# First full kernel: top-25 neighbour max-pool, linear layer, residual and layer norm, with raw semaphores across five engines

A Trainium2 kernel in raw Bass, reviewed for correctness before it was run.

## The reference

~~~python
import numpy as np
import jax
import jax.numpy as jnp
def _softmax(x, axis=-1):
    return jax.nn.softmax(x, axis=axis)
def _gelu(x):
    return jax.nn.gelu(x, approximate=True)
def _silu(x):
    return jax.nn.silu(x)
def _sigmoid(x):
    return jax.nn.sigmoid(x)
def _layernorm(x, axis=-1, eps=1e-5):
    m = jnp.mean(x, axis=axis, keepdims=True)
    v = jnp.var(x, axis=axis, keepdims=True)
    return (x - m) / jnp.sqrt(v + eps)
def _scatter_add(tgt, idx, src, axis=0):
    return tgt.at[idx].add(src)
def _segment_sum(src, seg, n):
    return jax.ops.segment_sum(src, seg, n)
kernel_name = 'mk_adj_resnorm_d1_adj_256_44df92'
def setup_inputs(seed: int = 0):
    np.random.seed(seed)
    _w = jnp.asarray
    def _rec_inputs():
        import jax
        import jax.numpy as jnp
        _gk = jax.random.key(seed)
        x = -0.0005146 + 1 * jax.random.normal(jax.random.fold_in(_gk, 1), (8, 2048, 256), jnp.float32)
        _w = (1.0 + jnp.arange(2048, dtype=jnp.float32)) ** -0.5
        _w = _w / _w.mean()
        _pij = jnp.clip(0.015625 * _w[:, None] * _w[None, :], 0.0, 1.0)
        _a = jax.random.uniform(jax.random.fold_in(_gk, 2), (8, 2048, 2048)) < _pij
        adj = _a.astype(jnp.int32)
        return x, adj
    x, adj = _rec_inputs()
    def _L0_gnn_setup():
        import jax, jax.numpy as jnp
        import numpy as np
        B, N, C, OUT, S = (4, 2048, 256, 256, 25)
        DENSITY = 0.008
        key = jax.random.key(seed)
        kA, kX, kW = jax.random.split(key, 3)
        A = jax.random.bernoulli(kA, DENSITY, (B, N, N)).astype(jnp.int32)
        X = jax.random.normal(kX, (B, N, C), dtype=jnp.float32)
        W = jax.random.normal(kW, (2 * C, OUT), dtype=jnp.float32) * np.float32(1.0 / np.sqrt(2 * C))
        b = jnp.zeros((OUT,), dtype=jnp.float32)
        return {'A': A, 'X': X, 'W': W, 'b': b}
    _L0_gnn_all = _L0_gnn_setup()
    _L0_gnn_in = {k: v for k, v in _L0_gnn_all.items() if k in ('W', 'b', )}
    del _L0_gnn_all
    return {
        "x": x,
        "adj": adj,
        "L0_gnn_W": _L0_gnn_in["W"],
        "L0_gnn_b": _L0_gnn_in["b"],
    }
def reference(x, adj, L0_gnn_W, L0_gnn_b):
    import jax
    import jax.numpy as jnp
    def _L0_gnn_ref(A, X, W, b):
        import jax, jax.numpy as jnp
        import numpy as np
        B, N, C, OUT, S = (4, 2048, 256, 256, 25)
        DENSITY = 0.008
        mask = A != 0
        neg_inf = jnp.float32(-jnp.inf)
        pri = -jnp.arange(N, dtype=jnp.float32)
        scores = jnp.where(mask, pri, neg_inf)
        vals, idx = jax.lax.top_k(scores, S)
        valid = vals > neg_inf
        feats = jax.vmap(lambda x, i: x[i])(X, idx)
        feats = jnp.where(valid[..., None], feats, neg_inf)
        agg = feats.max(axis=2)
        degree = mask.sum(axis=-1)
        agg = jnp.where((degree <= S)[..., None], jnp.maximum(agg, 0.0), agg)
        h = jnp.concatenate([X, agg], axis=-1)
        out = jax.nn.relu(jnp.einsum('bnf,fo->bno', h, W) + b)
        return out
    x = _layernorm(x + _L0_gnn_ref(adj, x, L0_gnn_W, L0_gnn_b), axis=-1)
    return x
_drawn_inputs = setup_inputs
def setup_inputs(seed=0):
    import zlib
    import numpy as np
    out = dict(_drawn_inputs(seed))
    spreads = {'L0_gnn_b': (0.0, 0.1)}
    factors = {}
    for name, (base, spread) in spreads.items():
        noise = np.random.default_rng([zlib.crc32(name.encode()), seed]).standard_normal(out[name].shape)
        drawn = base * np.exp(spread * noise) if base else spread * noise
        out[name] = jnp.asarray(drawn.astype(out[name].dtype))
    for name, factor in factors.items():
        out[name] = (out[name] * factor).astype(out[name].dtype)
    return out
~~~

## The kernel

A first version; none has passed the check yet.

The kernel finds each node's first 25 neighbours by packing the adjacency row into 8-bit words on TensorE. VectorE then ranks the nonzero words, expands the best 26 of them and ranks their bits. GpSimd gathers the chosen feature rows, VectorE takes their maximum, and TensorE applies the layer in fp32 with the bias as a K=1 matmul. Residual and layer norm follow. Two tile slots and per-engine loops over tile pairs let mask work for pair j+1 overlap the layer and normalization of pair j.

~~~python
from contextlib import ExitStack
import concourse.bass as bass
from concourse import mybir
P = 128
S = 25
WORD = 8
TOP = 32
WORDS_KEPT = S + 1
CAND = WORDS_KEPT * WORD
EPS = 1e-5
BIG = 3.4028234663852886e38
ALU = mybir.AluOpType
ACT = mybir.ActivationFunctionType
AX = mybir.AxisListType
BF16 = mybir.dt.bfloat16
F32 = mybir.dt.float32
I32 = mybir.dt.int32
def build(nc, x, adj, w, bias, out):
    B, N, C = x.shape
    OUT = w.shape[1]
    TILES = B * N // P
    PER_GRAPH = N // P
    CHUNKS = N // P
    NW = N // WORD
    WPC = P // WORD
    CT = C // P
    KT = w.shape[0] // P
    assert TILES % 2 == 0 and PER_GRAPH % 2 == 0 and KT == 2 * CT
    OFF = N + WORD
    x_rows = x.rearrange("b n c -> (b n) c")
    x_tiles = x.rearrange("b (t p) c -> (b t) p c", p=P)
    adj_tiles = adj.rearrange("b (t p) m -> (b t) p m", p=P)
    out_tiles = out.rearrange("b (t p) c -> (b t) p c", p=P)
    with ExitStack() as ctx:
        def sb(name, shape, dt):
            return ctx.enter_context(nc.sbuf_tensor(name, shape, dt))
        def ps(name, shape, dt):
            return ctx.enter_context(nc.psum_tensor(name, shape, dt))
        def sem(name):
            return ctx.enter_context(nc.semaphore(name))
        ident_b = sb("ident_b", [P, P], BF16)
        ident_f = sb("ident_f", [P, P], F32)
        pack_f = sb("pack_f", [P, WPC], F32)
        pack_tmp = sb("pack_tmp", [P, WPC, WORD], F32)
        pack = sb("pack", [P, WPC], BF16)
        word_rank = sb("word_rank", [P, NW], F32)
        bit_of = sb("bit_of", [P, WORDS_KEPT, WORD], I32)
        behind = sb("behind", [P, WORDS_KEPT, WORD], F32)
        row_base = sb("row_base", [P, TILES // 2], F32)
        ones_row = sb("ones_row", [1, P], F32)
        w_sb = sb("w_sb", [P, KT, OUT], F32)
        b_row = sb("b_row", [1, OUT], F32)
        eps_col = sb("eps_col", [P, 1], F32)
        adj_sb = sb("adj_sb", [P, 2, N], I32)
        x_sb = sb("x_sb", [P, 2, C], F32)
        sign = sb("sign", [P, 2, N], BF16)
        mask_t = sb("mask_t", [P, 2, N], BF16)
        got = sb("got", [P, 2, S, C], F32)
        index = sb("index", [P, 2, TOP], I32)
        low = sb("low", [P, 2], F32)
        high = sb("high", [P, 2], F32)
        h_t = sb("h_t", [P, 2, KT * P], F32)
        y = sb("y", [P, 2, OUT], F32)
        shift = sb("shift", [P, 2], F32)
        rstd = sb("rstd", [P, 2], F32)
        std = sb("std", [P, 2], F32)
        stat = sb("stat", [P, 2, 2], F32)
        result = sb("result", [P, 2, OUT], F32)
        agg = sb("agg", [P, 2, C], F32)
        ranked = sb("ranked", [P, NW], F32)
        key = sb("key", [P, NW], F32)
        word_top = sb("word_top", [P, TOP], F32)
        word_int = sb("word_int", [P, WORDS_KEPT], I32)
        word_at = sb("word_at", [P, WORDS_KEPT], I32)
        bits_on = sb("bits_on", [P, WORDS_KEPT, WORD], I32)
        score = sb("score", [P, WORDS_KEPT, WORD], F32)
        cand = sb("cand", [P, CAND], F32)
        top = sb("top", [P, TOP], F32)
        first = sb("first", [P, 1], F32)
        fill = sb("fill", [P, S], F32)
        chosen = sb("chosen", [P, S], F32)
        agg_raw = sb("agg_raw", [P, C], F32)
        halves = sb("halves", [P, 6], F32)
        turned_ps = ps("turned_ps", [P, N], BF16)
        bits_ps = ps("bits_ps", [P, 2, 512], F32)
        ht_ps = ps("ht_ps", [P, KT * P], F32)
        layer_ps = ps("layer_ps", [P, 512], F32)
        const_pool = sem("const_pool")
        const_vec = sem("const_vec")
        weights_in = sem("weights_in")
        adj_in = [sem(f"adj_in{i}") for i in range(2)]
        x_in = [sem(f"x_in{i}") for i in range(2)]
        sign_ready = sem("sign_ready")
        turned = sem("turned")
        mask_ready = sem("mask_ready")
        bits_ready = sem("bits_ready")
        bits_used = sem("bits_used")
        index_ready = sem("index_ready")
        gathering = sem("gathering")
        gathered = [sem(f"gathered{i}") for i in range(2)]
        got_used = sem("got_used")
        agg_ready = sem("agg_ready")
        ht_ready = sem("ht_ready")
        ht_moved = sem("ht_moved")
        layer_ready = sem("layer_ready")
        y_ready = sem("y_ready")
        stat_ready = sem("stat_ready")
        std_ready = sem("std_ready")
        scale_ready = sem("scale_ready")
        result_ready = sem("result_ready")
        stored = [sem(f"stored{i}") for i in range(2)]
        vec = sem("vec")
        block = ctx.enter_context(nc.Block())
        PAIRS = TILES // 2
        @block.sync
        def _(sp):
            sp.dma_start(w_sb[:], w.rearrange("(k p) o -> p k o", p=P)).then_inc(weights_in, 16)
            sp.dma_start(b_row[:], bias.rearrange("(a o) -> a o", a=1)).then_inc(weights_in, 16)
            def load_adj(t, i):
                sp.dma_start(adj_sb[:, i, :], adj_tiles[t]).then_inc(adj_in[i], 16)
            def load_x(t, i):
                sp.dma_start(x_sb[:, i, :], x_tiles[t]).then_inc(x_in[i], 16)
            def store(t, i):
                sp.dma_start(out_tiles[t], result[:, i, :]).then_inc(stored[i], 16)
            for i in range(2):
                load_adj(i, i)
                load_x(i, i)
            with sp.Fori(0, PAIRS - 1) as j:
                for i in range(2):
                    sp.wait_ge(sign_ready, 2 * j + i + 1)
                    load_adj(2 * j + (i + 2), i)
                for i in range(2):
                    sp.wait_ge(y_ready, 2 * j + i + 1)
                    load_x(2 * j + (i + 2), i)
                    sp.wait_ge(result_ready, 2 * j + i + 1)
                    store(2 * j + i, i)
            for i in range(2):
                sp.wait_ge(result_ready, TILES - 1 + i)
                store(TILES - 2 + i, i)
            for i in range(2):
                sp.wait_ge(stored[i], 16 * PAIRS)
        CONST_POOL = 8 + WORD + 2 + WORD
        @block.gpsimd
        def _(pool):
            pool.memset(ident_b[:], 0.0).then_inc(const_pool, 1)
            pool.memset(ident_f[:], 0.0).then_inc(const_pool, 1)
            pool.memset(pack_tmp[:], 0.0).then_inc(const_pool, 1)
            pool.memset(ones_row[:], 1.0).then_inc(const_pool, 1)
            pool.memset(eps_col[:], EPS).then_inc(const_pool, 1)
            pool.iota(word_rank[:], pattern=[[-256, NW]], base=256 * NW, channel_multiplier=0,
                      allow_small_or_imprecise_dtypes=True).then_inc(const_pool, 1)
            pool.iota(behind[:], pattern=[[0, WORDS_KEPT], [-1, WORD]], base=WORD, channel_multiplier=0,
                      allow_small_or_imprecise_dtypes=True).then_inc(const_pool, 1)
            pool.iota(row_base[:].rearrange("p (b h) -> p b h", b=B), pattern=[[N, B], [0, PER_GRAPH // 2]],
                      base=OFF, channel_multiplier=0,
                      allow_small_or_imprecise_dtypes=True).then_inc(const_pool, 1)
            for c in range(WORD):
                pool.memset(bit_of[:, :, c], 1 << (WORD - 1 - c)).then_inc(const_pool, 1)
            pool.wait_ge(const_pool, 8 + WORD)
            for m in (ident_b, ident_f):
                pool.affine_select(out=m[:], in_=m[:], compare_op=ALU.not_equal, fill=1.0, base=0,
                                   pattern=[[-1, P]], channel_multiplier=1).then_inc(const_pool, 1)
            for c in range(WORD):
                pool.affine_select(out=pack_tmp[:, :, c], in_=pack_tmp[:, :, c], compare_op=ALU.not_equal,
                                   fill=float(1 << (WORD - 1 - c)), base=-c, pattern=[[-WORD, WPC]],
                                   channel_multiplier=1).then_inc(const_pool, 1)
            def gather(i):
                for k in range(S):
                    pool.indirect_dma_start(
                        out=got[:, i, k, :], out_offset=None, in_=x_rows,
                        in_offset=bass.IndirectOffsetOnAxis(ap=index[:, i, k:k + 1], axis=0),
                    ).then_inc(gathered[i], 16)
            for i in range(2):
                pool.wait_ge(index_ready, i + 1)
                gather(i)
            with pool.Fori(1, PAIRS) as j:
                for i in range(2):
                    pool.wait_ge(index_ready, 2 * j + i + 1)
                    pool.wait_ge(got_used, 2 * j + i - 1)
                    pool.sem_inc(gathering, 1)
                    gather(i)
        @block.scalar
        def _(act):
            def make_mask(j, i):
                act.wait_ge(adj_in[i], 16 * (j + 1))
                act.activation(sign[:, i, :], adj_sb[:, i, :], ACT.Sign).then_inc(sign_ready, 1)
            def move_mask(j, i):
                act.wait_ge(turned, 2 * j + i + 1)
                act.activation(mask_t[:, i, :], turned_ps[:], ACT.Square).then_inc(mask_ready, 1)
            def move_h(j, i):
                act.wait_ge(ht_ready, 2 * j + i + 1)
                act.activation(h_t[:, i, :], ht_ps[:], ACT.Copy).then_inc(ht_moved, 1)
            def take_std(j, i):
                act.wait_ge(stat_ready, 2 * j + i + 1)
                act.activation(std[:, i:i + 1], stat[:, i, 1:2], ACT.Sqrt,
                               bias=eps_col[:]).then_inc(std_ready, 1)
            def normalize(j, i, stored_before):
                act.wait_ge(scale_ready, 2 * j + i + 1)
                if stored_before:
                    act.wait_ge(stored[i], 16 * j)
                act.activation(result[:, i, :], y[:, i, :], ACT.Identity, bias=shift[:, i:i + 1],
                               scale=rstd[:, i:i + 1]).then_inc(result_ready, 1)
            act.wait_ge(const_pool, 8 + WORD)
            for i in range(2):
                make_mask(0, i)
                move_mask(0, i)
            for i in range(2):
                make_mask(1, i)
                move_mask(1, i)
                move_h(0, i)
                take_std(0, i)
                normalize(0, i, False)
            with act.Fori(1, PAIRS - 1) as j:
                for i in range(2):
                    make_mask(j + 1, i)
                    move_mask(j + 1, i)
                    move_h(j, i)
                    take_std(j, i)
                    normalize(j, i, True)
            for i in range(2):
                move_h(PAIRS - 1, i)
                take_std(PAIRS - 1, i)
                normalize(PAIRS - 1, i, True)
        @block.tensor
        def _(pe):
            def turn_mask(j, i, before):
                pe.wait_ge(sign_ready, 2 * j + i + 1)
                if before:
                    pe.wait_ge(mask_ready, 2 * j + i)
                for c in range(CHUNKS):
                    mm = pe.transpose(turned_ps[:, c * P:(c + 1) * P], sign[:, i, c * P:(c + 1) * P], ident_b[:])
                mm.then_inc(turned, 1)
            def pack_words(j, i, before):
                pe.wait_ge(mask_ready, 2 * j + i + 1)
                if before:
                    pe.wait_ge(bits_used, 2 * j + i - 1)
                for c in range(CHUNKS):
                    mm = pe.matmul(bits_ps[:, i, c * WPC:(c + 1) * WPC], mask_t[:, i, c * P:(c + 1) * P],
                                   pack[:], start=True, stop=True)
                mm.then_inc(bits_ready, 1)
            def turn_h(j, i, before):
                pe.wait_ge(x_in[i], 16 * (j + 1))
                if before:
                    pe.wait_ge(ht_moved, 2 * j + i)
                pe.wait_ge(agg_ready, 2 * j + i + 1)
                for c in range(CT):
                    pe.transpose(ht_ps[:, c * P:(c + 1) * P], x_sb[:, i, c * P:(c + 1) * P], ident_f[:])
                for c in range(CT):
                    mm = pe.transpose(ht_ps[:, (CT + c) * P:(CT + c + 1) * P], agg[:, i, c * P:(c + 1) * P],
                                      ident_f[:])
                mm.then_inc(ht_ready, 1)
            def layer(j, i, before):
                if before:
                    pe.wait_ge(y_ready, 2 * j + i)
                pe.matmul(layer_ps[:, 0:OUT], ones_row[:], b_row[:], start=True, stop=False)
                pe.wait_ge(ht_moved, 2 * j + i + 1)
                for k in range(KT):
                    mm = pe.matmul(layer_ps[:, 0:OUT], h_t[:, i, k * P:(k + 1) * P], w_sb[:, k, :],
                                   start=False, stop=(k == KT - 1))
                mm.then_inc(layer_ready, 1)
            pe.wait_ge(const_pool, CONST_POOL)
            pe.wait_ge(const_vec, 2)
            pe.wait_ge(weights_in, 32)
            for i in range(2):
                turn_mask(0, i, i > 0)
                pack_words(0, i, False)
            for i in range(2):
                turn_mask(1, i, True)
                pack_words(1, i, True)
                turn_h(0, i, i > 0)
                layer(0, i, i > 0)
            with pe.Fori(1, PAIRS - 1) as j:
                for i in range(2):
                    turn_mask(j + 1, i, True)
                    pack_words(j + 1, i, True)
                    turn_h(j, i, True)
                    layer(j, i, True)
            for i in range(2):
                turn_h(PAIRS - 1, i, True)
                layer(PAIRS - 1, i, True)
        @block.vector
        def _(dve):
            dve.wait_ge(const_pool, CONST_POOL)
            dve.tensor_reduce(pack_f[:], pack_tmp[:], AX.X, ALU.add).then_inc(const_vec, 1)
            dve.wait_ge(const_vec, 1)
            dve.tensor_copy(pack[:], pack_f[:]).then_inc(const_vec, 1)
            links = [0]
            def link(ins):
                ins.then_inc(vec, 1)
                links[0] += 1
                dve.wait_ge(vec, links[0])
            def restart():
                dve.sem_clear(vec)
                links[0] = 0
            def top_of(values, best):
                for r in range(0, TOP, 8):
                    link(dve.max(best[:, r:r + 8], values))
                    if r + 8 < TOP:
                        link(dve.match_replace(values, best[:, r:r + 8], values, 0.0))
            def find(j, i):
                dve.wait_ge(bits_ready, 2 * j + i + 1)
                link(dve.scalar_tensor_tensor(ranked[:], bits_ps[:, i, 0:NW], 0.0, word_rank[:], ALU.is_gt, ALU.mult))
                link(dve.tensor_tensor(key[:], ranked[:], bits_ps[:, i, 0:NW], ALU.add))
                dve.engine_nop().then_inc(bits_used, 1)
                top_of(key[:], word_top)
                link(dve.tensor_copy(word_int[:], word_top[:, 0:WORDS_KEPT]))
                link(dve.tensor_scalar(word_at[:], word_int[:], 8, 3, ALU.logical_shift_right,
                                       ALU.logical_shift_left))
                link(dve.tensor_tensor(bits_on[:], word_int[:, :, None].to_broadcast([P, WORDS_KEPT, WORD]),
                                       bit_of[:], ALU.bitwise_and))
                link(dve.tensor_tensor(score[:], word_at[:, :, None].to_broadcast([P, WORDS_KEPT, WORD]),
                                       behind[:], ALU.add))
                link(dve.scalar_tensor_tensor(cand[:], bits_on[:].rearrange("p a b -> p (a b)"), 0.0,
                                              score[:].rearrange("p a b -> p (a b)"), ALU.is_gt, ALU.mult))
                top_of(cand[:], top)
                dve.tensor_scalar(low[:, i:i + 1], top[:, S:S + 1], 0.0, -BIG, ALU.is_gt, ALU.mult)
                dve.tensor_scalar(high[:, i:i + 1], top[:, 0:1], 0.0, BIG, ALU.is_gt, ALU.mult)
                link(dve.tensor_scalar_max(first[:], top[:, 0:1], float(WORD + 1)))
                link(dve.tensor_scalar(fill[:], top[:, 0:S], 0.0, first[:], ALU.is_equal, ALU.mult))
                link(dve.tensor_tensor(chosen[:], fill[:], top[:, 0:S], ALU.add))
                base = row_base[:, bass.ds(j, 1)]
                dve.tensor_scalar(index[:, i, 0:S], chosen[:], -1.0, base, ALU.mult, ALU.add).then_inc(index_ready, 1)
            def reduce(j, i, before):
                dve.wait_ge(gathered[i], 16 * S * (j + 1))
                dve.tensor_reduce(agg_raw[:], got[:, i, :, :].rearrange("p k c -> p c k"), AX.X,
                                  ALU.max).then_inc(got_used, 1)
                dve.wait_ge(got_used, 2 * j + i + 1)
                if before:
                    dve.wait_ge(ht_ready, 2 * j + i - 1)
                dve.tensor_scalar(agg[:, i, :], agg_raw[:], low[:, i:i + 1], high[:, i:i + 1],
                                  ALU.max, ALU.min).then_inc(agg_ready, 1)
            def finish(j, i, before):
                dve.wait_ge(layer_ready, 2 * j + i + 1)
                if before:
                    dve.wait_ge(result_ready, 2 * j + i - 1)
                dve.scalar_tensor_tensor(y[:, i, :], layer_ps[:, 0:OUT], 0.0, x_sb[:, i, :], ALU.max,
                                         ALU.add).then_inc(y_ready, 1)
                dve.wait_ge(y_ready, 2 * j + i + 1)
                link(dve.bn_stats(halves[:], y[:, i, :]))
                dve.bn_aggr(stat[:, i, :], halves[:]).then_inc(stat_ready, 1)
                dve.wait_ge(std_ready, 2 * j + i + 1)
                link(dve.reciprocal(rstd[:, i:i + 1], std[:, i:i + 1]))
                dve.scalar_tensor_tensor(shift[:, i:i + 1], stat[:, i, 0:1], -1.0, rstd[:, i:i + 1],
                                         ALU.mult, ALU.mult).then_inc(scale_ready, 1)
            def pair(j, before):
                find(j + 1, 0)
                reduce(j, 1, before)
                finish(j, 0, before)
                find(j + 1, 1)
                reduce(j + 1, 0, True)
                finish(j, 1, before)
            find(0, 0)
            find(0, 1)
            reduce(0, 0, False)
            pair(0, False)
            restart()
            with dve.Fori(1, PAIRS - 1) as j:
                pair(j, True)
                restart()
            reduce(PAIRS - 1, 1, True)
            finish(PAIRS - 1, 0, True)
            finish(PAIRS - 1, 1, True)
_INS = ["x", "adj", "L0_gnn_W", "L0_gnn_b"]
def kernel(**inputs):
    import numpy as np
    import concourse.bacc as bacc
    from concourse.bass_utils import run_bass_kernel_spmd
    nc = bacc.Bacc("TRN2", target_bir_lowering=False, num_devices=1)
    arrays, args = {}, []
    for name in _INS:
        a = np.ascontiguousarray(inputs[name])
        arrays[f"in_{name}"] = a
        args.append(nc.dram_tensor(f"in_{name}", a.shape, mybir.dt.from_np(a.dtype), kind="ExternalInput").ap())
    out = nc.dram_tensor("out", inputs["x"].shape, F32, kind="ExternalOutput").ap()
    build(nc, *args, out)
    return run_bass_kernel_spmd(nc, [arrays], core_ids=[0]).results[0]["out"]
~~~

## The check

The check is the build for the chip, then a run in the instruction-level simulator with its race detector on. The run must end, and the outputs must be finite and agree with the reference within bounds. The ways it can end:

A. it passes
B. a data race: two accesses to the same memory (SBUF, PSUM or DRAM) that nothing orders, a PSUM bank conflict among them
C. a semaphore race: a wait that different increments can meet, or an increment or clear that is not ordered with a wait and can change what the wait sees
D. deadlock or hang: instructions wait on each other for ever, whether the build finds the cycle, the simulator stops, or the run times out
E. NaN or inf turns up in an output or on the way
F. wrong values: finite, but they differ from the reference by more than the check allows
G. a read of memory that was never written or still holds another tile's data, or an access out of bounds
H. the build refuses the kernel: no space, an operand or instruction that the hardware rules do not allow, or a check of the builder such as low-precision accumulation
I. the chip stops the program with an error

## The review, before the run

The sizes are TILES=128, PAIRS=64, NW=256, WPC=16 and KT=4. Below, t = 2j+i.

**Constants.** Pool adds 5+3+8=16 to `const_pool`, waits for 16, then adds 2+8. `CONST_POOL` is 26. ACT needs only `eps_col` and waits for 16. `pack[p,w]` is 2^(7-p%8) where p//8=w, which is exact in bf16.

**Selection arithmetic.**
- `key` is 256(256-w)+bits, at most 65791, so fp32 is exact.
- `word_at` is (key>>8)<<3 = 8(256-w). Adding `behind` = 8-c gives score 2056-m for neighbour m.
- `row_base` holds 2048b+2056, so the index is 2048b+m. Column j covers graph j//8, which matches 16 tiles per graph.
- 26 nonzero words always contain the first 26 set bits. `top[:, S:S+1]` therefore tests degree > 25.
- Degree 0 picks row 2047 and `high`=0 forces the result to 0. Degree 1 to 25 clamps at 0. Both agree with the reference.
- Exhausted rounds of `match_replace` only replace 0 with 0.

**PSUM.** `turned_ps` takes 2 banks, `bits_ps` 2, `ht_ps` 1 and `layer_ps` 1, six of eight in all.
- `turned_ps`: PE waits `mask_ready` ≥ t before overwriting.
- `bits_ps`: one bank per slot. PE waits `bits_used` ≥ t-1, which is tile t-2. The `engine_nop` that increments it follows a linked wait on the second PSUM read.
- `ht_ps`: PE waits `ht_moved` ≥ t.
- `layer_ps`: PE waits `y_ready` ≥ t. The bias matmul with `start=True` covers all 128×256 outputs before the four accumulating ones.
- Packed-word matmuls use `start=True` on disjoint columns and never accumulate, so clearing the bank's written-bits loses no data.

**SBUF reuse.**
- `sign[i]`: ACT has already waited `turned` for tile t-2.
- `mask_t[i]` and `h_t[i]`: the reading matmuls of t-2 precede, in PE order, the transposes whose semaphore ACT waits on.
- `agg[i]`: DVE waits `ht_ready` ≥ t-1.
- `y`, `rstd`, `shift`: DVE waits `result_ready` ≥ t-1.
- `result[i]`: ACT waits `stored[i]` ≥ 16j.
- `x_sb[i]`: SP waits `y_ready` ≥ t+1, which is transitively after the PE transposes.
- `got[i]`: Pool waits `got_used` ≥ t-1, and reduces run in tile order.
- `index[i]`: `find(j+1, i)` always follows `reduce(j, i)`, which waited for all 25 gathers.
- `low` and `high` are written without `link`, but later linked instructions on the same in-order engine complete before `reduce` reads them.

**Semaphores.** `gathered[i]` is waited only at full multiples of 400, and the next batch starts after `got_used`. No partial count is trusted, and the maximum is 25600. `vec` is incremented, waited and cleared by DVE alone. Each link is waited at once, so `restart()` has nothing outstanding; a loop trip uses 52 links. `gathering` is never waited on and does no harm.

**Deadlock.** In trip j, adjacency for pair j+1 needs SP to have finished results of pair j-1, which ACT normalized earlier. `find(j+1,0)` needs only ACT's first two steps of that trip. `turn_h(j,0)` needs `reduce(j,0)` from the previous pair, and `turn_h(j,1)` needs `reduce(j,1)`, which precedes `finish(j,0)`. Both gathers needed in the trip have their indices ready. Loop ends 62 and 63 line up with the epilogues; SP loads up to tile 127. No cycle was found.

**Initialization, dtypes, space.** Every column read is written: 256 word columns, 25 index columns and 6 `bn_stats` values. Both shift ops are bitwise on int32. Reductions are fp32. bf16 transposes write bf16 PSUM. Each VectorE instruction has at most one PSUM input. SBUF use is about 110 KiB per partition.

**Least trusted.** `base = row_base[:, bass.ds(j, 1)]` is a pointer scalar at a register-held offset inside the DVE loop. No text at hand confirms that this operand accepts one, so a build refusal is the main risk. The 50 indirect DMAs that can be in flight come second: 50×128 = 6400 row descriptors.

Chances: A 64%, B 8%, C 4%, D 5%, E 1%, F 4%, G 2%, H 11%, I 1%.

Forecast: A

## The result

The version passed the check.

## Why

Only the pass is shown, with no earlier try and no run with a part left out. The orderings below come from the code, and every "would break" is not run. Here t = 2j+i.

**The `vec` chain.** `link` adds one to `vec` and waits at once for the Python count. In the loop body these waits have fixed values, so each trip must start from zero. The prologue uses 24+24+52 = 100 links and a loop trip 52; `restart()` runs before the loop and at each trip's end. Every increment has been waited for by then, so the clear has nothing outstanding. Without these calls the loop's waits would be 101 to 152. From the second trip on they would already be met, and dependent VectorE steps would lose their order.

**PSUM slots.** `bits_ps = ps("bits_ps", [P, 2, 512], F32)` gives each slot a whole 2 KiB bank. TensorE may fill one slot while VectorE reads the other. A last dimension of 256 columns would suffice for the data but would put both slots in one bank and let those accesses collide. Within a slot, `pe.wait_ge(bits_used, 2 * j + i - 1)` asks for the release of tile t-2. The `engine_nop` that gives it comes after the linked second read.

**Gathers.** Each tile starts 25 indirect DMAs, and two tiles can be in flight. `gathered[i]` is one semaphore per slot. It is waited for only at `16 * S * (j + 1)`, and the slot's next batch waits for `got_used`. With one semaphore for both slots, the later tile's partial increments could satisfy the earlier tile's wait. `index[:, i]` is rewritten only after `reduce(j, i)` has waited for all gathers that read it.

**Normalization buffers.** `dve.wait_ge(result_ready, 2 * j + i - 1)` holds back `y`, and later `rstd` and `shift`, until tile t-2 is normalized. `act.wait_ge(stored[i], 16 * j)` holds back `result`. With one store fewer in the `stored` threshold, no other printed wait would keep the last pair's normalization from overwriting `result` while the store still reads it. The `result_ready` wait is less clearly needed: `layer_ready` for tile t depends on ACT's `move_h` for tile t, which already follows the normalization of tile t-2 in ACT's order.

**Selection.** `key` reaches at most 65,791 and the gather index is below 16,384, so fp32 holds both exactly. `WORDS_KEPT = S + 1` matters. If 26 neighbours lie in 26 different words, 25 words yield only 25 candidates. Then `top[:, S:S+1]` is zero, `low` becomes zero, and a negative maximum is wrongly clamped. The bounds also match the reference at degree zero (`high` is 0) and at degree 1 to 25 (`low` is 0).

**Row base.** One `row_base` column serves a pair, and a graph has eight pairs, so `h` has `PER_GRAPH // 2` columns. The pass shows that the build accepts `row_base[:, bass.ds(j, 1)]` as a pointer scalar inside the loop, which the code alone did not settle.

**Not settled.** The pass does not show which waits are essential or how close the values came to the bounds. It does not show whether the drawn graphs contain a row of degree zero. The purpose of `pool.sem_inc(gathering, 1)` is also open, since no printed line waits on it.

## On a chip

No chip run is shown, so a simulator pass leaves open how the Pool queue copes with up to 50 indirect DMAs of 128 rows each in flight. The Trainium skill, in "Debugging Trainium Hangs", lists too many descriptors for the SBUF carveout on the Pool queue as a cause of hangs. Whether this load reaches that limit is not shown.

## The review in hindsight

The forecast was right. The deciding step was to write each reuse wait as a tile number: `bits_used`, `got_used`, `ht_ready` and `result_ready` at t-1 all mean that tile t-2 is done, while the single-buffered `turned_ps`, `ht_ps` and `layer_ps` wait for t, meaning tile t-1. With the loop ends 62 and 63 checked against the epilogues, the review found no place for a race or a deadlock.

The selection arithmetic was closed with real maxima, and the 26-word argument was made explicitly. The `low` and `high` writes without `link` were noticed and answered by the many linked steps that follow.

The largest remaining doubt was the pointer scalar at a register-held offset, marked as unsupported by any text. That was a fair place for the 11% on H, and the build accepted it.

No real flaw was found. On `vec`, the review gives 52 links per trip but does not say that the prologue's 100 make the restart before the loop necessary.

## What to carry to other kernels

In a hand-synchronized kernel with two slots, translate every reuse wait into "tile t-k is done" and compare k with the number of buffers. Where a loop body uses waits with fixed counts, check that the semaphore starts each trip at the same value and that no increment or wait is outstanding at the clear. Give each in-flight DMA slot its own semaphore and wait only for the full count of all the DMAs outstanding on it, as the Trainium skill advises in "DMA: Bandwidth & Descriptors". Give PSUM slots that two engines touch at once separate banks, even when the data would fit in one.
